# A change to a kernel

A Trainium2 kernel in raw Bass. Each change is traced through the code before it is run; then its result is given, and at the end why.

## The inputs

From the reference program:

~~~python
kernel_name = 'mk_flamingo_gated_d4_seqx_r8_b9ae39'
~~~

The reference program's inputs, by name, type and shape:

~~~text
x: float32 [8, 56, 128]
ctx_1024: float32 [8, 1500, 128]
mask_BxS2_ff1: float32 [8, 1500]
mask_BxS2_bk0: bool [8, 1500]
g_xattn: float32 [4]
g_ffn: float32 [4]
L0_xattn_wq: float32 [128, 128]
L0_xattn_wk: float32 [128, 128]
L0_xattn_wv: float32 [128, 128]
L0_xattn_ln_gamma: float32 [128]
L0_xattn_ln_beta: float32 [128]
L0_xattn_dense_w: float32 [128, 128]
L0_xattn_dense_b: float32 [128]
L0_ffn_w_gate: float32 [512, 128]
L0_ffn_w_up: float32 [512, 128]
L0_ffn_w_down: float32 [128, 512]
L1_xattn_q_w: float32 [128, 128]
L1_xattn_q_b: float32 [128]
L1_xattn_k_w: float32 [128, 128]
L1_xattn_k_b: float32 [128]
L1_xattn_v_w: float32 [128, 128]
L1_xattn_v_b: float32 [128]
L1_xattn_o_w: float32 [128, 128]
L1_xattn_o_b: float32 [128]
L1_ffn_router_w: float32 [16, 128]
L1_ffn_gate_up_w: float32 [16, 128, 256]
L1_ffn_down_w: float32 [16, 128, 128]
L1_ffn_shared_gate_w: float32 [256, 128]
L1_ffn_shared_up_w: float32 [256, 128]
L1_ffn_shared_down_w: float32 [128, 256]
L2_xattn_ln_x_w: float32 [128]
L2_xattn_ln_x_b: float32 [128]
L2_xattn_ln_l_w: float32 [128]
L2_xattn_ln_l_b: float32 [128]
L2_xattn_Wq: float32 [128, 512]
L2_xattn_Wkv: float32 [128, 1024]
L2_xattn_q_scale: float32 [64]
L2_xattn_k_scale: float32 [64]
L2_xattn_Wo: float32 [512, 128]
L2_xattn_ln_o_w: float32 [128]
L2_xattn_ln_o_b: float32 [128]
L2_ffn_w1: float32 [512, 128]
L2_ffn_b1: float32 [512]
L2_ffn_w2: float32 [128, 512]
L2_ffn_b2: float32 [128]
L2_ffn_gamma: float32 [128]
L2_ffn_beta: float32 [128]
L3_xattn_Wv: float32 [128, 128]
L3_xattn_Wk: float32 [128, 128]
L3_xattn_Wq: float32 [128, 128]
L3_xattn_Wo: float32 [128, 128]
L3_xattn_bo: float32 [128]
L3_ffn_gate_w: float32 [8, 128]
L3_ffn_gate_up_w: float32 [8, 1024, 128]
L3_ffn_down_w: float32 [8, 128, 512]
~~~

## The kernel

This version passes the check below. Parts that the changes do not touch are left out, as marked.

~~~python
from contextlib import ExitStack, contextmanager
import numpy as np
import concourse.bass as bass
from concourse import mybir
F32 = mybir.dt.float32
F16 = mybir.dt.float16
BF16 = mybir.dt.bfloat16
U8 = mybir.dt.uint8
ALU = mybir.AluOpType
ACT = mybir.ActivationFunctionType
AX = mybir.AxisListType
D = 128
B = 8
S = 56
N = B * S
NT = 4
TT = N // NT
# ... lines 18 to 21 left out
SP = 64
H16, HD16 = 16, 8
H8, HD8 = 8, 64
I2 = H8 * HD8
FF = 512
# ... lines 27 to 112 left out
class Chain:
    def __init__(self, eng, sem):
        self.eng, self.sem, self.n, self.turns = eng, sem, 0, None
    def step(self, ins):
        ins.then_inc(self.sem, 1)
# ... lines 118 to 120 left out
    def link(self, ins):
        self.step(ins)
# ... lines 123 to 125 left out
        before = self.n
# ... lines 127 to 133 left out
        self.eng, self.sem, self.n = eng, sem, 0
# ... lines 135 to 143 left out
def build(nc, io, out):
    ctx = ExitStack()
    with ctx:
        def sb(name, shape, dt=F32):
            return ctx.enter_context(nc.sbuf_tensor(name, shape, dt))[tuple(slice(0, n) for n in shape)]
        def sem(name):
            return ctx.enter_context(nc.semaphore(name))
# ... lines 151 to 154 left out
        d_att = nc.dram_tensor("d_att", (B, H16, S, HD16), F32).ap()
# ... lines 156 to 239 left out
        y2 = carve([TT, NT, D])
# ... lines 241 to 268 left out
        at0 = carve([S, B, D])
# ... lines 270 to 290 left out
        at[0] = core_end
        clnT_s = [carve([D, 2, CL], F16) for _ in range(2)]
        cln_s = [carve([KP, KT + 1, D]) for _ in range(2)]
        qtT = carve([D, 2, H8, N], F16)
        latT = carve([D, 2, N], F16)
        ctxT = carve([D, H8, N])
        qT2 = ctxT
        sscl = [carve([KP, N]) for _ in range(2)]
        pexp = [carve([KP, N]) for _ in range(2)]
        rnl = carve([S, B, H8])
        at[0] = max(at[0], l1_end)
        m2 = carve([D, H8, D])
        w_kT2 = carve([D, 4, D])
        w_vT2 = carve([D, 4, D])
        w_o2 = carve([D, 4, D])
        w_q2 = carve([D, I2])
        qk_col = carve([D, 2])
        at[0] = core_end
        kst = [carve([D, 4, C], F16) for _ in range(3)]
        v3s = [carve([KP, KT, 192]) for _ in range(2)]
        q3 = arena[:, big_at:big_at + 2 * N].bitcast(F16).rearrange("p (g n) -> p g n", g=4)
        v3c = [arena[0:KP, big2_at + KT * D * p:big2_at + KT * D * p + KT * D].rearrange("p (j d) -> p j d", j=KT) for p in range(2)]
        q_hi = carve([D, N], F16)
        q_lo = carve([D, N], F16)
        qst3 = carve([D, B, 4, 4, S], F16)
        p3 = [carve([KP, 16, S]) for _ in range(2)]
        o3 = carve([D, B, 4, S])
        mx3 = [carve([TT, 2, 4, 3]) for _ in range(2)]
        m3 = carve([TT, 2, 64])
        sm8 = carve([TT, 8, NT, 8])
        wt3 = carve([TT, NT, 8])
        at[0] = core_end
        h3 = [carve([D, 4, N]) for _ in range(2)]
        wh3 = [carve([D, 2, 2 * FF], F16) for _ in range(2)]
        xTh = carve([D, 2, N], F16)
        q_z = wex[0][0:TT, 0:FF].rearrange("p (t d) -> p t d", t=NT)
        q_y = wex[0][0:TT, FF:2 * FF].rearrange("p (t d) -> p t d", t=NT)
        q_xT = wex[1][:, N:2 * N]
        qT0 = arena[:, 28762:28762 + N]
        q_st = wex[1][0:TT, 2 * N:2 * N + 24].rearrange("p (t n) -> p t n", t=NT)
        q_mv = wex[1][0:TT, 2 * N + 24:2 * N + 32].rearrange("p (t n) -> p t n", t=NT)
        q_ve, q_rs, q_nb, q_half = (wex[1][0:TT, 2 * N + 32 + 4 * k:2 * N + 36 + 4 * k] for k in range(4))
        ld_c = [sem(f"context_loaded{i}") for i in range(2)]
        ld_q = sem("queries_loaded")
        q_rows, q_act, q_pe, q_pool = sem("query_norms"), sem("queries_act"), sem("queries_pe"), sem("queries_pool")
        ld_t = [sem(f"turned_context_loaded{i}") for i in range(2)]
        ld_a = [sem(f"first_weights_loaded{i}") for i in range(3)]
        ld_w = sem("weights_loaded")
        a_ready = sem("first_weights_ready")
        st = [sem(f"context_results_stored{i}") for i in range(2)]
        a_full, a_free = sem("act_banks_full"), sem("act_banks_free")
        d_full, d_free = sem("dve_banks_full"), sem("dve_banks_free")
        wsum_in, wsum = sem("weight_sums_ready"), sem("weight_sums_summed")
        w_ready = sem("weights_ready")
        lk_full, lk_taken = sem("later_keys_full"), sem("later_keys_taken")
        lv_full, lv_taken = sem("later_values_full"), sem("later_values_taken")
        l_lo = sem("later_keys_remainders")
        h_used = sem("first_hidden_banks_used")
        ld_x = [sem(f"later_context_loaded{k}") for k in range(4)]
        st_l = [sem(f"later_results_stored{i}") for i in range(SETS)]
        c_var, c_sd = sem("context_variance"), sem("context_deviation")
        l0_var, l0_sd = sem("l0_variance"), sem("l0_deviation")
        l0_kn, l0_kaff = sem("l0_keys_normalised"), sem("l0_keys_affine")
        l0_w, l0_rhs = sem("l0_value_weights"), sem("l0_rhs_ready")
        l0_kp = sem("l0_kprime_ready")
        k_hi_ready, cln_hi = sem("l3_k_hi_ready"), sem("context_hi_ready")
        qt_hi = sem("l2_queries_hi_ready")
        sq_used = sem("l2_squares_used")
        acc_full, acc_used = sem("kv_sums_full"), sem("kv_sums_used")
        rn_sq, rn_sd = sem("l2_key_squares"), sem("l2_key_norms")
        dve_s, pool_s = sem("dve_steps"), sem("pool_steps")
        pe_passed = sem("tensor_waits_passed")
        operand, product = sem("operand_ready"), sem("product_ready")
        to_act, from_act = sem("act_input_ready"), sem("act_output_ready")
        ln_var, ln_rstd = sem("variance_ready"), sem("rstd_ready")
        ctx_done = sem("context_pass_done")
        h_in = [sem(f"hidden_products{m}") for m in range(2)]
        h_rows, h_turned, h_cols = sem("hidden_tile_ready"), sem("hidden_tile_turned"), sem("hidden_tile_copied")
        l0_att = sem("l0_attention_ready")
        l0_blk, l0_kv, l0_num = sem("l0_block_weights"), sem("l0_joined_sums"), sem("l0_numerators")
        l0_st, l0_ld = sem("l0_attention_stored"), sem("l0_attention_loaded")
        l1_ld, l1_zero = sem("l1_loaded"), sem("l1_padding_set")
        l1_kv, l1_ak = sem("l1_keys_values_products"), sem("l1_keys_values_copied")
        l1_k, l1_sr = sem("l1_keys_ready"), sem("l1_scores_read")
        l1_kq, l1_s, l1_m = sem("l1_key_blocks"), sem("l1_scores"), sem("l1_shifted")
        l1_p, l1_t, l1_pt = sem("l1_probs"), sem("l1_probs_transposed"), sem("l1_probsT_ready")
        l1_o, l1_on, l1_ot = sem("l1_out"), sem("l1_out_normalised"), sem("l1_out_transposed")
        l1_done = sem("l1_pair_done")
        ex_ld = [sem(f"expert_loaded{i}") for i in range(2)]
        ex_ldd = [sem(f"expert_down_loaded{i}") for i in range(2)]
        ex_hi, ex_split = sem("expert_weights_hi_ready"), sem("expert_weights_split")
        ex_gu, ex_act, ex_h = sem("expert_gate_up"), sem("expert_activated"), sem("expert_hidden")
        ex_dn, ex_w, ex_acc = sem("expert_down"), sem("expert_weighted"), sem("expert_added")
        ld_m = sem("layer_weights_loaded")
        st_m = sem("latents_stored")
        l2_ld = [sem(f"l2_loaded{i}") for i in range(2)]
        l2_s, l2_sc, l2_p, l2_pv = sem("l2_sim"), sem("l2_scaled"), sem("l2_probs"), sem("l2_pv_tile")
        l2_m = sem("l2_joined_matrices")
        ld_rn = sem("latent_key_norms_loaded")
        l2_zero = sem("l2_queries_zeroed")
        l2_kn = sem("l2_latent_key_norms")
        l2_acc, l2_den = sem("l2_probs_added"), sem("l2_denominators")
        l2_done = sem("l2_batch_done")
        l3_ld = [[sem(f"l3_keys_loaded{i}_{u}") for u in range(2)] for i in range(3)]
        l3_ldv = [sem(f"l3_values_loaded{i}") for i in range(2)]
        l3_pad = sem("l3_pad_loaded")
        l3_v = sem("l3_values_spread")
        l3_q = sem("l3_queries_ready")
        l3_mx = [sem(f"l3_max_sim{r}") for r in range(2)]
        l3_mxd = sem("l3_max_done")
        l3_dg, l3_sh, l3_row = sem("l3_maxima_ready"), sem("l3_maxima_turned"), sem("l3_shift_rows_ready")
        l3_s0 = sem("l3_sim_upper_heads")
        l3_s, l3_p, l3_pv, l3_o = sem("l3_sim"), sem("l3_probs"), sem("l3_pv_tile"), sem("l3_out_copied")
        l3_done = sem("l3_attention_done")
        st_out = sem("out_stored")
        lat_ready, l3_free, out_ready = sem("latents_ready"), sem("l2_memory_free"), sem("out_ready")
        def query_masks(eng, b, src):
            eng.tensor_tensor(qst3[:, b:b + 1].rearrange("p o g h q -> p (o g) h q"),
                              src.unsqueeze(2).broadcast_to([D, 4, 4, S]),
                              gm4.unsqueeze(1).unsqueeze(3).broadcast_to([D, 4, 4, S]), ALU.mult).then_inc(l3_q, 1)
        block = ctx.enter_context(nc.Block())
        def batch(t, b):
            names = "abcd"[:len(t.shape) - 2]
            return t[bass.ds(b, 1)].rearrange("o p " + " ".join(names) + " -> (o p) " + " ".join(names))
        k3_in = d_k3.rearrange("n g e (d s) c -> n (g e d) s c", s=2)
        def later_context(u):
            at = 500 * ((u - 12) % 3)
            return wex[(u - 12) // 3][:, at:at + 500] if u < 18 else arena[:, SQK_AT + 500 * (u - 18):][:, 0:500]
        def keys_taken(u):
            return (a_free, 3 + a_uses(u) + 7) if u < B else (lk_taken, u - B + 1)
        def values_taken(u):
            return (a_free, 3 + a_uses(u) + 8) if u < B else (lv_taken, u - B + 1)
        @block.sync
        def _(sp):
            def load_context(b, p):
                src = io["ctx"][bass.ds(b, 1)].rearrange("o (p j) d -> (o p) j d", j=KT)
                sp.dma_start(c_in[p][0:112], src[0:112]).then_inc(ld_c[p], 16)
                sp.dma_start(c_in[p][112:KP], src[112:KP]).then_inc(ld_c[p], 16)
            def load_turned(b, p):
                sp.dma_start(cT[p].rearrange("p j n -> p (j n)"), batch(io["ctxT"], b)).then_inc(ld_t[p], 16)
            n_first = 4
            first = [[(ident, io["cst"][:, 0:D]),
                      (vec[:, 0:n_first, :], io["vec"][0:n_first].unsqueeze(0).broadcast_to([D, n_first, D]))],
                     [(w_k3, io["L3_wkT"]), (w_l0[:, 0, :], io["L0_wk"]), (w_l0[:, 1, :], io["L0_wv"])],
                     [(w_v3, io["L3_wvT"]), (em, io["mask"].rearrange("b (p j) -> p b j", j=KT)), (w_k2, io["L2_wk"])]]
            for k, loads in enumerate(first):
                for dst, src in loads:
                    sp.dma_start(dst, src).then_inc(ld_a[k], 16)
                if k == 0:
                    sp.dma_start(x, io["x"].rearrange("(t p) d -> p t d", p=TT)).then_inc(ld_q, 16)
                    load_turned(0, 0)
                    sp.dma_start(w_q0, io["L0_wq"]).then_inc(ld_q, 16)
                    load_context(0, 0)
            load_context(1, 1)
            load_turned(1, 1)
            rest = [(wraw, io["wquant"]), (cst[:, D:CST_N], io["cst"][:, D:CST_N]),
                    (vec[:, n_first:, :], io["vec"][n_first:].unsqueeze(0)
                     .broadcast_to([D, len(V128) - n_first, D])),
                    (sel, io["sel"]), (kmask, io["kmask"].rearrange("b (p j) -> p b j", j=KT)),
                    (w_d0, io["L0_wd"]), (w_r3, io["L3_router"]), (w_q3, io["L3_wqT"]),
                    (w_o3, io["L3_woT"]), (qks, io["qks"].unsqueeze(0).broadcast_to([D, 2, HD8])),
                    (b1v, io["b1"].unsqueeze(0).broadcast_to([D, FF])),
                    (gates, io["gates"].unsqueeze(0).broadcast_to([D, 8]))]
            def store_results(b, p, more=True):
                sp.wait_ge(d_free, 6 * b + 3 + 3)
                sp.dma_start(batch(d_cln, b), cln[p].rearrange("p j d -> p (j d)")).then_inc(st[p], 16)
                if more:
                    sp.wait_ge(a_full, a_uses(b) + 8)
                    load_turned(b + 2, p)
                    sp.wait_ge(l0_rhs, b + 1)
                    load_context(b + 2, p)
                if b == B - 1:
                    store_later(b)
                    sp.wait_ge(ctx_done, 1)
                    sp.dma_start(c56T, io["c56T"]).then_inc(l1_ld, 16)
                sp.wait_ge(d_free, 6 * b + 3 + 6)
                sp.dma_start(batch(d_clnT, b), clnT[p]).then_inc(st[p], 16)
                if b < B - 1:
                    store_later(b)
            def load_later(u):
                b, third = UNITS[u]
                sp.dma_start(later_context(u), io["ctxT"][b][:, 500 * third:500 * third + 500]).then_inc(ld_x[(u - 12) // 3], 16)
            def store_later(u):
                (b, third), h = UNITS[u], u % SETS
                sp.wait_ge(l_lo, u + 1)
                sp.dma_start(k3_in[b, :, :, 500 * third:500 * third + 500], late_k3[h]).then_inc(st_l[h], 16)
                sp.wait_ge(*values_taken(u))
                sp.dma_start(batch(d_v3, b)[:, 4 * D * third:4 * D * third + 4 * D], late_v[h]).then_inc(st_l[h], 16)
            portions = {1: rest[0:1], 2: rest[1:2], 3: rest[2:5], 4: rest[5:9], 5: rest[9:12]}
            for b in range(B):
                store_results(b, b % 2, more=b + 2 < B)
                for dst, src in portions.get(b, ()):
                    sp.dma_start(dst, src).then_inc(ld_w, 16)
                if b >= 2:
                    load_later(10 + b)
                if b == 6:
                    for dst, name in ((w_l1, "L1_w"), (w_col1, "L1_cols"), (w_r1, "L1_router")):
# ... lines 488 to 499 stand in the diff
            for u in range(18, 24):
                load_later(u)
            for u in range(13, 24):
                store_later(u)
                if u == 14:
                    sp.wait_ge(lv_full, 14 - B + 1)
                    load_experts1(0, 0)
                if u == 17:
                    sp.wait_ge(lv_full, 17 - B + 1)
                    load_experts1(1, 1)
            sp.wait_ge(lv_full, 23 - B + 1)
            for dst, name in ((w_kT2, "L2_wkT"), (w_vT2, "L2_wvT"), (w_o2, "L2_wo"), (w_q2, "L2_wq"),
                              (qk_col, "qk_cols")):
                sp.dma_start(dst, io[name]).then_inc(ld_m, 16)
            with sp.Fori(0, E1 // G1 // 2 - 1) as i:
                for p in range(2):
                    g = 2 * i + p
                    sp.wait_ge(ex_dn, G1 * (g + 1))
                    load_experts1(g + 2, p)
            sp.wait_ge(lat_ready, 1)
            sp.dma_start(d_lat.rearrange("(t p) d -> p t d", p=TT), y).then_inc(st_m, 16)
            sp.wait_ge(lat_ready, 2)
            sp.dma_start(d_latT, latT).then_inc(st_m, 16)
            sp.wait_ge(st_m, 32)
            def load_keys2(b, p):
                sp.dma_start(clnT_s[p][:, :, 0:C], batch(d_clnT, b)).then_inc(l2_ld[p], 16)
                sp.dma_start(clnT_s[p][:, :, C:CL], d_latT[:, :, bass.ds(b * S, S)]).then_inc(l2_ld[p], 16)
                src = batch(d_cln, b).rearrange("p (j d) -> p j d", j=KT)
                sp.dma_start(cln_s[p][0:112, 0:KT, 0:D], src[0:112]).then_inc(l2_ld[p], 16)
                sp.dma_start(cln_s[p][112:KP, 0:KT, 0:D], src[112:KP]).then_inc(l2_ld[p], 16)
                sp.dma_start(cln_s[p][0:S, KT, 0:D], d_lat[bass.ds(b * S, S), :]).then_inc(l2_ld[p], 16)
            for p in range(2):
                sp.wait_ge(st[p], 32 * (B // 2 + 1))
            for h in range(SETS):
                sp.wait_ge(st_l[h], 32 * 24 // SETS)
            for b in range(2):
                load_keys2(b, b)
            sp.wait_ge(l2_kn, 1)
            sp.dma_start(d_rl.rearrange("(t p) h -> p t h", p=TT), qss[:, 1, :].rearrange("p (t h) -> p t h", t=NT))\
                .then_inc(st_m, 16)
            sp.wait_ge(st_m, 48)
            sp.dma_start(rnl, d_rl.rearrange("(b q) h -> q b h", b=B)).then_inc(ld_rn, 16)
            with sp.Fori(0, B // 2 - 1) as i:
                for p in range(2):
                    b = 2 * i + p
                    sp.wait_ge(l2_pv, (KT + 1) * (b + 1) + 2)
                    load_keys2(b + 2, p)
            def load_keys3(b, p, part):
                cols = (slice(0, 500), slice(500, C))[part]
                src = d_k3[b].rearrange("g e (d s) c -> e s d g c", s=2)
                both = d_k3[b].rearrange("g e r c -> e r g c")
                for hh in range(4):
                    sp.dma_start(kst[p][32 * hh + 8:32 * hh + 24, :, cols], both[hh, :, :, cols]).then_inc(l3_ld[p][part], 16)
                    sp.dma_start(kst[p][32 * hh + 24:32 * hh + 32, :, cols], src[hh, 0, :, :, cols])\
                        .then_inc(l3_ld[p][part], 16)
            def load_values3(b, p):
                src = batch(d_v3, b).rearrange("p (j d) -> p j d", j=KT)
                sp.dma_start(v3c[p][0:112], src[0:112]).then_inc(l3_ldv[p], 16)
                sp.dma_start(v3c[p][112:KP], src[112:KP]).then_inc(l3_ldv[p], 16)
            sp.wait_ge(l3_free, 1)
            for p in range(3):
                for hh in range(4):
                    sp.dma_start(kst[p][32 * hh:32 * hh + 8],
                                 io["pad"][hh % 2]).then_inc(l3_pad, 16)
            for b in range(3):
                for part in range(2):
                    load_keys3(b, b, part)
            sp.wait_ge(l3_free, 2)
            for b in range(2):
                load_values3(b, b)
            for b in range(B - 2):
                if b + 3 < B:
                    sp.wait_ge(l3_s0, KT * b + 4)
                    sp.wait_ge(l3_s, KT * b + 4)
                    load_keys3(b + 3, b % 3, 0)
                sp.wait_ge(l3_v, b + 1)
                load_values3(b + 2, b % 2)
# ... lines 577 to 598 left out
        def _(pe):
# ... lines 600 to 661 left out
                    mm = pe.matmul(ps[0:D, 6 + p, 0:D + 2], kpr[:, j, :], rhs0[:, j, :],
                                   start=(j == 0), stop=(j == KT - 1))
                mm.then_inc(acc_full, 1)
            def l2_keys(turn, p, first_use, tiles=range(KT), bank=0):
                pe.wait_ge(d_free, 6 * turn + 3)
                for j in tiles:
                    k = bank + bank_a(turn, first_use + j)
                    for n, (a, w) in enumerate(((0, 0), (0, 1), (1, 0))):
                        mm = pe.matmul(ps[0:KP, k, :], clnT[p][:, a, KP * j:KP * j + KP], w_k2h[:, w, :],
                                       start=(n == 0), stop=(n == 2))
                    mm.then_inc(a_full, 1)
            def context(b, p, loads, first=False):
                pe.wait_ge(ld_t[p], 16 * loads)
                if first:
                    pe.wait_ge(a_ready, 1)
                for u in range(3):
                    k = bank_d(b, u)
                    for j in range(4):
                        mm = pe.matmul(ps[0:KP, k, D * j:D * j + D], cT[p][:, 4 * u + j, :], w_c,
                                       start=True, stop=True)
                    mm.then_inc(d_full, 1)
                if first:
                    query_rows()
                    pe.wait_ge(ld_a[1], 16 * A_LOADS[1])
                if first:
                    pe.wait_ge(a_ready, 2)
                for u in range(6):
                    k = bank_a(b, u)
                    for j in range(2):
                        mm = pe.matmul(ps[0:KP, k, 256 * j:256 * j + 256], cT[p][:, 2 * u + j, :],
                                       w_l0[:, :, :].rearrange("p a n -> p (a n)"), start=True, stop=True)
                    mm.then_inc(a_full, 1)
                if first:
                    pe.wait_ge(ld_a[2], 16 * A_LOADS[2])
                later_keys(cT[p][:, 0:4, :], bank_a(b, 6)).then_inc(a_full, 1)
                later_values(cT[p][:, 0:4, :], bank_a(b, 7)).then_inc(a_full, 1)
                if not first:
                    l0_sums(b - 1, 1 - p)
                if first:
                    query_columns()
                    pe.wait_ge(a_ready, 3)
                else:
                    l2_keys(b, 1 - p, 8, range(KT // 2))
                pe.wait_ge(d_free, 6 * b + 3 + 3)
                for u in range(3):
                    k = bank_d(b, 3 + u)
                    for j in range(4):
                        mm = pe.transpose(ps[0:D, k, KP * j:KP * j + KP], cln[p][:, 4 * u + j, :],
                                          ident[0:KP, 0:KP])
                    mm.then_inc(d_full, 1)
                if not first and b < B - 1:
                    l2_keys(b, 1 - p, 8, range(KT // 2, KT))
            context(0, 0, 1, first=True)
            for b in range(1, B):
                context(b, b % 2, b // 2 + 1)
            l0_sums(B - 1, 1)
            op.next()
            for b in range(B):
                mm = pe.transpose(ps[0:D, b // 4, D * (b % 4):D * (b % 4) + D], kv_all[:, b, 0:D], ident)
            mm.then_inc(product, 1)
            op.next()
            for b in range(B):
                mm = pe.matmul(ps[0:D, 2 + b // 4, D * (b % 4):D * (b % 4) + D], kvt[:, b, :], w_l0[:, 1, :],
                               start=True, stop=True)
            mm.then_inc(product, 1)
            pe.wait_ge(wsum_in, 2)
            pe.matmul(ps[0:D, 5, 0:5], cs("mean"), mw, start=True, stop=True).then_inc(wsum, 1)
            pe.wait_ge(acc_used, B + 2)
            later(8)
            for b in range(B):
                if b in (0, 3):
                    pe.wait_ge(l0_kv, 1 + b // 3)
                mm = pe.matmul(ps[0:S, 2 + b // 3, 144 * (b % 3):144 * (b % 3) + 144], qT0[:, S * b:S * b + S], kvs[:, b, :],
                               start=True, stop=True)
                if b in (2, 5, 7):
                    mm.then_inc(l0_num, 1)
            pe.wait_ge(l1_ld, L1_LOADS * 16)
            pe.matmul(ps[0:D, 1, 0:N], w_l1[:, 1, :], c56T, start=True, stop=True).then_inc(l1_kv, 1)
# ... lines 740 to 749 stand in the diff
            l2_keys(B, 1, 0, range(KT // 2, KT), bank=3)
            def head_parity(w, r):
                return w.rearrange("p (h r d) -> p r h d", r=2, d=HD16)[:, r]
            for r in range(2):
                pe.matmul(ps[SP * r:SP * r + S, 2, :], cs("mean", 1)[:, 0:S],
                          head_parity(vec[0:1, V128.index("L1_vb"), :], r).unsqueeze(1).broadcast_to([1, B, 8, HD16]),
                          start=True, stop=False, skip_group_check=True)
            for b in range(B):
                for r in range(2):
                    mm = pe.matmul(ps[SP * r:SP * r + S, 2, 64 * b:64 * b + 64], c56T[:, S * b:S * b + S],
                                   head_parity(w_l1[:, 2, :], r), start=False, stop=True, skip_group_check=True)
                    if b == B - 1:
                        mm.then_inc(l1_kv, 1)
            def quantised_ffn(n, first, n_first, second):
                op.next()
                zps = ps[0:D, 0, 0:256].bitcast(BF16)
                for t in range(NT):
                    mm = pe.transpose(zps[:, TT * t:TT * t + TT], zq[:, t, :], ident_h[0:TT, 0:TT])
                mm.then_inc(product, 1)
                op.next()
                for t in range(NT):
                    if n == 0 and t == NT - 1:
                        pe.wait_ge(h_used, 1)
                    for m in range(n_first):
                        pe.matmul(ps[0:TT, h_bank(n, t, m), :], zqT[:, TT * t:TT * t + TT], wquant[:, first + m, :],
                                  start=True, stop=True).then_inc(h_in[m], 1)
                if n == 0:
                    later(13, 14)
                else:
                    keep_clock(26, 7)
                def turn_hidden(t):
                    pe.wait_ge(h_rows, NT * n + t + 1)
                    hps = ps[0:D, 4 + t % 2, 0:256].bitcast(BF16)
                    for c in range(4):
                        mm = pe.transpose(hps[:, TT * c:TT * c + TT], hq[:, t, D * c:D * c + D],
                                          ident_h[0:TT, 0:TT])
                    mm.then_inc(h_turned, 1)
                turn_hidden(0)
                for t in range(NT):
                    if t + 1 < NT:
                        turn_hidden(t + 1)
                    pe.wait_ge(h_cols, NT * n + t + 1)
                    for c in range(4):
                        mm = pe.matmul(ps[0:TT, 2, D * t:D * t + D], hqT[:, c, TT * t:TT * t + TT],
                                       wquant[:, second, D * c:D * c + D], start=(c == 0), stop=(c == 3))
                mm.then_inc(product, 1)
            later(10, 11, 12)
            pe.wait_ge(w_ready, 1)
            pe.wait_ge(l1_ak, 3)
            pe.wait_ge(a_free, a_uses(B) + 3 + KT)
            quantised_ffn(0, 0, 2, 2)
            later(15, 16, 17, 18)
            op.next()
            transposes(z, 0)
            op.next()
            pe.matmul(ps[0:D, 1, 0:N], w_l1[:, 0, :], xT, start=True, stop=True).then_inc(product, 1)
            op.next()
            pe.matmul(ps[0:D, 2, 0:N], cs("rot"), q1T[:, 0:N], start=True, stop=True).then_inc(product, 1)
            later(19)
            op.next()
            def scores1(i):
                pe.wait_ge(l1_kq, i + 1)
                if i:
                    pe.wait_ge(l1_sr, i)
                for e in range(2):
                    at = (2 * i + e) * S
                    for half in range(2):
                        mm = pe.matmul(ps[64 * e:64 * e + 64, half, :], q1T[:, at:at + 64],
                                       kblk[i % 2][:, e, 8 * half:8 * half + 8, :].rearrange("p h s -> p (h s)"),
                                       start=True, stop=True)
                mm.then_inc(l1_s, 1)
            def turn_probs1(i):
                pe.wait_ge(l1_p, i + 1)
                for h in range(8):
                    mm = pe.transpose(ps[0:D, 2 + 2 * (i % 2) + h // 4, D * (h % 4):D * (h % 4) + D],
                                      pr1[i % 2][:, 2 * h:2 * h + 2, :].rearrange("p r s -> p (r s)"), ident)
                mm.then_inc(l1_t, 1)
            def out1(i):
# ... lines 828 to 923 left out
            def sim2(b, p, t):
# ... lines 925 to 928 left out
                for n, (a, q) in enumerate(((0, 0), (0, 1), (1, 0))):
# ... lines 930 to 1009 left out
            def sim3(b, t):
# ... lines 1011 to 1013 left out
                for g in range(4):
                    for r in range(2):
                        rows = slice(64 * r, 64 * r + 64)
# ... lines 1017 to 1061 left out
            for k, names in enumerate((("numA", "numB"), ("denA", "denB"))):
                parts = [(cs(names[0])[:, D * h:D * h + D], o3[:, :, h, :]) for h in range(3)]
                parts += [(cs(names[1]), o3[:, :, 3, :])]
                for n, (w, o) in enumerate(parts):
# ... lines 1066 to 1077 left out
            def gate_up3(e, p, c):
                for m in range(2):
                    at = FF * m + D * c
                    for n, (a, w) in enumerate(((0, 0), (1, 0), (0, 1))):
# ... lines 1082 to 1107 left out
        def _(act):
# ... lines 1109 to 1136 left out
            def context(b, p, loads, first=False, more=True):
                if first:
                    act.wait_ge(ld_q, 32)
                    act.wait_ge(q_rows, 1)
                    for t in range(NT):
                        ins = act.activation(q_z[:, t, :], x[:, t, :], ACT.Identity, bias=q_nb[:, t:t + 1],
                                             scale=q_rs[:, t:t + 1])
                    ins.then_inc(q_act, 1)
# ... lines 1145 to 1147 left out
                if first:
                    act.wait_ge(q_rows, 2)
                    for t in range(NT):
                        ins = act.activation(q_y[:, t, :], ps[0:TT, 7, D * t:D * t + D], ACT.Identity,
                                             bias=q_nb[:, t:t + 1], scale=q_rs[:, t:t + 1])
                    ins.then_inc(q_act, 1)
# ... lines 1154 to 1183 left out
            for ms in (range(0, 3), range(3, 5)):
                for m in ms:
                    ins = act.activation(arena[:, FF * (m % 3):FF * (m % 3) + FF], wraw[:, m, :], ACT.Abs,
                                         accum_out=mw[:, m:m + 1])
                ins.then_inc(wsum_in, 1)
# ... lines 1189 to 1196 left out
            for r in range(2):
                act.wait_ge(l1_kv, 3 + r)
                rows = slice(SP * r, SP * r + S)
# ... lines 1200 to 1287 left out
            def shift_rows3(b):
                act.wait_ge(l3_sh, b + 1)
                for r, heads in ((0, slice(0, 2)), (64, slice(2, 4))):
# ... lines 1291 to 1334 left out
        def _(pool):
# ... lines 1336 to 1390 left out
            def key_blocks(i):
                for e in range(2):
                    at = (2 * i + e) * S
                    ins = pool.tensor_tensor(kblk[i % 2][:, e, :, 0:S], k1T[:, at:at + S].unsqueeze(1)
                                             .broadcast_to([D, 16, S]), cs("hmask").unsqueeze(2)
                                             .broadcast_to([D, 16, S]), ALU.mult)
                    if e == 0:
                        ch.link(ins)
                ins.then_inc(l1_kq, 1)
# ... lines 1400 to 1412 left out
            def add_expert(e, p):
                pool.wait_ge(ex_w, e + 3)
                pool.tensor_tensor(y2, y2, big[:, :, D * p:D * p + D], ALU.add).then_inc(ex_acc, 1)
            rsqrt()
            ch.link(pool.memset(y2, 0.0))
# ... lines 1418 to 1422 left out
            with pool.Fori(0, B // 2) as i:
                for p in range(2):
                    b = 2 * i + p
                    for t in range(KT + 1):
# ... lines 1427 to 1429 left out
                        if t == 0:
                            pool.wait_ge(l2_den, b + 1)
                            ins = pool.tensor_tensor(psum2[p], pexp[(t + p) % 2],
                                                     cs("mean", KP)[:, 0:1].broadcast_to([KP, N]), ALU.mult)
                        else:
                            pool.wait_ge(l2_acc, n + 2)
                            ins = pool.tensor_tensor(psum2[p][0:rows], psum2[p][0:rows], pexp[(t + p) % 2][0:rows],
                                                     ALU.add)
                        ins.then_inc(l2_acc, 1)
# ... lines 1439 to 1465 left out
            ch.link(pool.memset(y2, 0.0))
# ... lines 1467 to 1470 left out
        def _(dve):
# ... lines 1472 to 1560 left out
            def rounded_weights(some):
                ch.sync()
                ch.step(dve.tensor_scalar(wraw[:, some], wraw[:, some], MAGIC, -1.0, ALU.subtract, ALU.max))
            def quantised_weights(some):
                ch.sync()
                dve.tensor_scalar(wquant[:, some], wraw[:, some], 1.0, None, ALU.min).then_inc(w_ready, 1)
# ... lines 1567 to 1618 left out
            def context(b, p, loads, first=False, more=True):
# ... lines 1620 to 1623 left out
                for j in range(KT):
                    if j % 4 == 0:
                        dve.wait_ge(d_full, 6 * b + j // 4 + 1)
                    ins = dve.scalar_tensor_tensor(cln[p][:, j, :], ps[0:KP, 3 + j // 4, D * (j % 4):D * (j % 4) + D],
                                                   sm[:, 6, j:j + 1], spread("L2_xb", KP, 1)[:, 0, :],
                                                   ALU.mult, ALU.add)
                    if j % 4 == 3:
                        ins.then_inc(d_free, 1)
# ... lines 1632 to 1641 left out
                for half in range(1 if more else 2):
                    n_units = 6 if more else 3
                    dve.wait_ge(a_free, a_uses(b) + 3 + n_units * (half + 1))
                    some = slice(2 * n_units * half, 2 * n_units * (half + 1))
                    ch.step(dve.tensor_reduce(sm[:, 10, :].rearrange("p (j a) -> p j a", a=2)[:, some], sq0[:, some],
                                              AX.X, ALU.add))
                ch.sync()
                dve.tensor_scalar(sm[:, 7, :], sm[:, 10, :], 1.0 / D, 1e-6, ALU.mult, ALU.add)\
                    .then_inc(l0_var, 1)
                if first:
                    key_weights()
                else:
                    l0_take(b - 1, 1 - p)
                dve.wait_ge(l0_sd, b + 1)
                ch.link(dve.reciprocal(sm[:, 9, :], sm[:, 8, :]))
                r = sm[:, 9, :].rearrange("p (j a) -> p j a", a=2)
                tt(sm[:, 11, 0:n], r[:, :, 1], em2[:, b, :], ALU.mult)\
                    .then_inc(l0_w, 1)
                tt(kn, kraw, r[:, :, 0:1].broadcast_to([KP, KT, D]), ALU.mult).then_inc(l0_kn, 1)
                if not more:
                    dve.wait_ge(l0_kn, b + 2)
                    ch.link(tt(kn, kn, spread("L0_g", KP, KT), ALU.mult))
                    ch.link(tt(kn, kn, spread("L0_b", KP, KT), ALU.add))
                    dve.tensor_scalar(kpr, kn, 0.0, 1e-6, ALU.max, ALU.add).then_inc(l0_kp, 1)
                if not first:
                    l2_norms(b, 8, range(KT // 2))
                turned_remainders(b, p, range(3 if more else 1))
                if not first and more:
                    l2_norms(b, 8, range(KT // 2, KT))
            def turned_remainders(b, p, units):
                for u in units:
                    dve.wait_ge(cln_hi, 3 * b + u + 1)
                    tt(clnT[p][:, 1, 500 * u:500 * u + 500], ps[0:D, 3 + u, 0:500],
                       clnT[p][:, 0, 500 * u:500 * u + 500], ALU.subtract).then_inc(d_free, 1)
            def query_norm(src, eps):
                for t in range(NT):
                    ch.step(dve.bn_stats(q_st[:, t, :], src(t)))
                ch.sync()
                for t in range(NT):
                    ch.step(dve.bn_aggr(q_mv[:, t, :], q_st[:, t, :]))
                ch.sync()
                dve.tensor_scalar(q_ve, q_mv[:, :, 1], eps, None, ALU.add).then_inc(ln_var, 1)
                rstd_in.next()
                dve.scalar_tensor_tensor(q_nb, q_mv[:, :, 0], -1.0, q_rs, ALU.mult, ALU.mult).then_inc(q_rows, 1)
            ch.link(dve.memset(q_half, -0.5))
            dve.wait_ge(ld_q, 32)
            query_norm(lambda t: x[:, t, :], 1e-5)
            statistics(0, 0, 1)
            l0_weights()
            context(0, 0, 1, first=True)
            for b in range(1, B):
                context(b, b % 2, b // 2 + 1, more=b < B - 1)
            l0_take(B - 1, 1)
            dve.wait_ge(acc_used, B + 2)
            dve.nop().then_inc(ctx_done, 1)
            dve.nop().then_inc(operand, 1)
            turned_remainders(B - 1, 1, range(1, 3))
            ch.link(dve.memset(nhalf, -0.5))
            product_in.next()
            dve.tensor_copy(kvt.rearrange("p b n -> p (b n)"), ps[0:D, 0:2, :].rearrange("p k n -> p (k n)"))\
                .then_inc(operand, 1)
            dve.wait_ge(l0_blk, 1)
            ch.step(tt(ktmp, cs("blk").unsqueeze(1).broadcast_to([D, B, D]),
                       kv_all[:, :, D + 1:D + 2].broadcast_to([D, B, D]), ALU.mult))
            ch.step(tt(kvs[:, :, D:D + 16], cs("hmask").unsqueeze(1).broadcast_to([D, B, 16]),
                       kv_all[:, :, D:D + 1].broadcast_to([D, B, 16]), ALU.mult))
            ch.sync()
            product_in.next()
            for k in range(2):
                some = slice(4 * k, 4 * k + 4)
                ch.link(tt(kvs[:, some, 0:D], ps[0:D, 2 + k, :].rearrange("p (b n) -> p b n", b=4),
                           w_q0.unsqueeze(1).broadcast_to([D, 4, D]), ALU.mult))
                tt(kvs[:, some, 0:D], kvs[:, some, 0:D], ktmp[:, some], ALU.add).then_inc(l0_kv, 1)
            weight_scales()
            for m in range(3):
                scaled_weights(m)
            rounded_weights(slice(0, 3))
            for k in range(3):
                n = 3 if k < 2 else 2
                dve.wait_ge(l0_num, k + 1)
                src = ps[0:S, 2 + k, 0:144 * n].rearrange("p (b n) -> p b n", n=144)
                r = rd0[:, 3 * k:3 * k + n]
                ch.link(dve.tensor_scalar(r, src[:, :, D:D + 16], 1e-6, None, ALU.add))
                ch.link(dve.reciprocal(r, r))
# ... lines 1726 to 1732 stand in the diff
            ch.link(tt(k1T, k1T, cs("cosk"), ALU.mult))
            tt(k1T, k1T, xT3, ALU.add).then_inc(l1_k, 1)
            ch.step(dve.memset(q1T[:, N:N + 8], 0.0))
            small_weights()
            l2_norms(B - 1, 8, range(KT // 2, KT))
            l2_norms(B, 0, range(KT // 2))
            turned(xT2, 2)
            key_biases()
            product_in.next()
            ch.link(tt(y, ps[0:TT, 0, :].rearrange("p (t n) -> p t n", t=NT), spread("L0_db"), ALU.add))
            layernorm(y, y, 1e-6, "L0_g", "L0_b")
            act_in.next()
            residual(0, y)
            for p in range(2):
                dve.wait_ge(st[p], 32 * (B // 2 + 1))
            layernorm(x, z, 1e-5)
            quantise(z, y, zq, ((2, 0), (3, 1)))
            product_in.next()
            dve.tensor_copy(zqT, ps[0:D, 0, 0:256].bitcast(BF16)[:, 0:N]).then_inc(operand, 1)
            l2_norms(B, 0, range(KT // 2, KT))
            dve.wait_ge(sq_used, KT * B + SQ)
            rn_flat = rn[:, :, :, :].rearrange("p b t h -> p (b t h)")
            dve.tensor_scalar(rn_flat, rn_flat, 1e-24, None, ALU.max).then_inc(rn_sq, 1)
            for t in range(NT):
                dve.wait_ge(h_in[1], t + 1)
                act_in.next()
                ch.link(dve.scalar_tensor_tensor(big2[:, t, :], ps[0:TT, h_bank(0, t, 1), :], acol[:, 3, t:t + 1],
                                                 big[:, t, :], ALU.mult, ALU.mult))
                if t == 0:
                    dve.nop().then_inc(h_used, 1)
                ch.step(dve.tensor_reduce(acol[:, 0, t:t + 1], big2[:, t, :], AX.X, ALU.max,
                                          apply_absolute_value=True))
            ch.sync()
            def down(scale_row, bias=None):
                product_in.next()
                for t in range(NT):
                    src = ps[0:TT, 2, D * t:D * t + D]
                    if bias:
                        ch.step(dve.scalar_tensor_tensor(y[:, t, :], src, acol[:, scale_row, t:t + 1],
                                                         spread(bias)[:, t, :], ALU.mult, ALU.add))
                    else:
                        ch.step(dve.tensor_scalar(y[:, t, :], src, acol[:, scale_row, t:t + 1], None, ALU.mult))
                ch.sync()
            quantise(big2, big3, hq, ((4, 2),), ffn=0)
            down(4)
            residual(4, y)
            layernorm(x, z, 1e-5)
            signal(operand)
            turned(xT, 0)
            product_in.next()
            q1 = q1T[:, 0:N]
            dve.tensor_scalar(q1, ps[0:D, 1, 0:N], w_col1[:, 0:1], None, ALU.add).then_inc(operand, 1)
            product_in.next()
            ch.step(tt(xT3, ps[0:D, 2, 0:N], cs("sinq"), ALU.mult))
            ch.link(tt(q1, q1, cs("cosq"), ALU.mult))
            tt(q1, q1, xT3, ALU.add).then_inc(operand, 1)
            def shift1(i):
                sc = sc1[i % 2]
                dve.wait_ge(l1_s, i + 1)
                if i > 1:
                    dve.wait_ge(l1_p, i - 1)
                tt(sc.rearrange("p (k h) s -> p k h s", k=2), ps[:, 0:2, :]
                   .rearrange("p k (h s) -> p k h s", h=8),
                   cs("causal").unsqueeze(1).unsqueeze(1).broadcast_to([D, 2, 8, SP]), ALU.add).then_inc(l1_sr, 1)
                dve.wait_ge(l1_sr, i + 1)
                ch.link(dve.tensor_reduce(m1[:, 0, :], sc, AX.X, ALU.max))
                tt(sc, sc, over(m1[:, 0, :], [D, 16, SP]), ALU.subtract).then_inc(l1_m, 1)
            def normalise1(i):
                dve.wait_ge(l1_o, i + 1)
                if i:
                    dve.wait_ge(l1_ot, i)
                outs = ps[:, 6, 0:8 * 36].rearrange("p (h e r n) -> p e h r n", h=8, e=2, r=2)
                for e in range(2):
                    rows = slice(64 * e, 64 * e + 64)
                    ch.step(dve.reciprocal(m1[rows, 1, :].rearrange("p (h r) -> p h r", r=2), outs[rows, e, :, :, HD16]))
                ch.sync()
                for e in range(2):
                    rows = slice(64 * e, 64 * e + 64)
                    r1 = m1[rows, 1, :].rearrange("p (h r) -> p h r", r=2)
                    ins = tt(o1[rows].rearrange("p (h r d) -> p h r d", h=8, r=2), outs[rows, e, :, :, 0:HD16],
                             r1.unsqueeze(3).broadcast_to([64, 8, 2, HD16]), ALU.mult)
                    if e == 0:
                        ch.step(ins)
                ins.then_inc(l1_on, 1)
# ... lines 1817 to 1853 left out
            def weigh_last(k, e, weight, first):
                dve.wait_ge(ex_acc, first + e + 2)
                residual(k, y2)
# ... lines 1857 to 1940 left out
            def batch2(b, p, first=False):
                for t in range(KT + 1):
# ... lines 1943 to 1947 left out
                    if first and t == 6:
                        rounded_weights(slice(3, 5))
                    if first and t == 8:
                        quantised_weights(slice(3, 5))
# ... lines 1952 to 2055 left out
def kernel(**inputs):
# ... lines 2057 to 2067 left out
    io = {
# ... lines 2069 to 2085 left out
        "L3_wvT": a["L3_xattn_Wv"].T.reshape(D, H16, HD16)[:, SLOT_HEAD].reshape(D, D),
# ... lines 2087 to 2119 left out
~~~

## The check

Each version is built for the chip and then run in the instruction-level simulator with its race detector on. The run must end, and the outputs must be finite and agree with the reference within bounds. A version can fail by a data race, a semaphore race, a deadlock, NaN or inf, wrong values, a read of memory that it has not written, or a refusal by the build. The simulator fills memory that was never written with NaN and refuses most reads of bytes that still belong to an earlier tile.

## Change 1, to the kernel above

~~~diff
--- before.py
+++ after.py
@@ -488,12 +488,15 @@
                         sp.dma_start(dst, io[name]).then_inc(l1_ld, 16)
             def load_experts1(g, p):
                 sp.dma_start(wex[p][:, 0:G1 * 3 * D], batch(io["L1_ex"], g)).then_inc(ex_ld[p], 16)
-            sp.wait_ge(l0_att, 1)
-            sp.dma_start(d_att.rearrange("b h n e -> n (b h) e"), at0.rearrange("n b (h e) -> n (b h) e", h=H16))\
-                .then_inc(l0_st, 16)
-            sp.wait_ge(l0_st, 16)
-            sp.dma_start(y2, d_att.rearrange("b h n e -> (b h n e)").rearrange("(t p d) -> p t d", p=TT, d=D))\
-                .then_inc(l0_ld, 16)
+            for k in range(3):
+                some = slice(3 * k, min(3 * k + 3, B))
+                sp.wait_ge(l0_att, k + 1)
+                sp.dma_start(d_att[some].rearrange("b h n e -> n (b h) e"),
+                             at0[:, some].rearrange("n b (h e) -> n (b h) e", h=H16)).then_inc(l0_st, 16)
+            att_rows = d_att.rearrange("b h n e -> (b h n e)").rearrange("(t p d) -> p t d", p=TT, d=D)
+            for k, some in enumerate((slice(0, 3), slice(3, NT))):
+                sp.wait_ge(l0_st, 16 * (k + 2))
+                sp.dma_start(y2[:, some], att_rows[:, some]).then_inc(l0_ld, 16)
             for u in range(8, 13):
                 store_later(u)
             sp.wait_ge(rn_sq, 1)
@@ -740,10 +743,10 @@
             pe.wait_ge(l1_ak, 1)
             pe.matmul(ps[0:D, 0, 0:N], cs("rot"), k1T, start=True, stop=True).then_inc(l1_kv, 1)
             later(9)
-            pe.wait_ge(l0_att, 1)
+            pe.wait_ge(l0_att, 3)
             l2_keys(B - 1, 0, 8, range(KT // 2, KT), bank=3)
             l2_keys(B, 1, 0, range(KT // 2), bank=3)
-            pe.wait_ge(l0_ld, 16)
+            pe.wait_ge(l0_ld, 32)
             transposes(y2, 2)
             op.next()
             by_tokens(xT2, w_d0[:, :], 0)
@@ -1726,7 +1729,7 @@
                 ins = tt(at0[:, 3 * k:3 * k + n].rearrange("p b (h e) -> p b h e", e=8),
                          src[:, :, 0:D].rearrange("p b (h e) -> p b h e", e=8),
                          r.unsqueeze(3).broadcast_to([S, n, 16, 8]), ALU.mult)
-            ins.then_inc(l0_att, 1)
+                ins.then_inc(l0_att, 1)
             quantised_weights(slice(0, 3))
             dve.wait_ge(l1_kv, 2)
             ch.step(tt(xT3, ps[0:D, 0, 0:N], cs("sink"), ALU.mult))
~~~

### Trace

Step 1. The hunks in order.
- Sync queue: one store at0 -> d_att and one load d_att -> y2 become three stores (batches 0-2, 3-5, 6-7) after l0_att 1, 2, 3. Two loads follow (y2 tiles 0-2, then tile 3) after l0_st 32 and 48. Semaphores: l0_att, l0_st, l0_ld.
- Tensor queue: `pe.wait_ge(l0_att, 1)` becomes 3 and `pe.wait_ge(l0_ld, 16)` becomes 32. This touches the l2_keys calls from bank 3 and the transposes of y2.
- Vector queue: `ins.then_inc(l0_att, 1)` moves inside the k loop, giving three increments instead of one.

Step 2. l0_att. The vector loop is `for k in range(3)`, with n = 3, 3, 2. At k=0 it writes at0[:, 0:3], at k=1 at0[:, 3:6], at k=2 at0[:, 6:8], and each product now carries one increment. These come from one engine whose queue is strict FIFO. Does value k+1 therefore mean that slice k is written? Each increment sits on the producing instruction, so it fires on completion, and only that engine raises the semaphore in the printed lines. The wait `sp.wait_ge(l0_att, k + 1)` therefore covers the slice that its store reads. The two printed consumers, on the sync and tensor queues, were both updated. Whether a left-out line also waits on l0_att cannot be seen.

Step 3. Store shapes. For k=0, `some` = 0:3; for k=1, 3:6; for k=2, slice(6, min(9, 8)) = 6:8. The destination `d_att[some].rearrange("b h n e -> n (b h) e")` is 56 x 48 x 8 for the first two and 56 x 32 x 8 for the last. The source `at0[:, some]` gives 56 x (3·16) x 8, then 56 x (2·16) x 8. The shapes match, and b and h still merge: on the DRAM side b's step 16·56·8 is 16 times h's step 56·8, and on the SBUF side 128 is 16 times 8. The partition stays in dim 0. The three stores cover batches 0 to 7 once each, with no overlap.

Step 4. Load ranges. One batch of d_att holds 16·56·8 = 7168 elements, which is 56 rows of 128. A y2 tile is TT = 112 rows, so it holds two batches. Tiles 0-2 are rows 0 to 335, hence batches 0 to 5, which are exactly stores 0 and 1. Tile 3 is batches 6 and 7, which is store 2. The intent is thus that the first load needs stores 0 and 1, and the second needs store 2. `slice(3, NT)` is 3:4, one tile. Both loads together fill y2.

Step 5. The tensor side of y2. `pe.wait_ge(l0_ld, 32)` asks for the sum of both loads, 16 + 16, and no other printed DMA raises l0_ld. The full total can be met only when both have landed, so the transposes of y2 are covered.

Step 6. PSUM banks. The vector loop reads banks 2, 3 and 4 through `src = ps[0:S, 2 + k, ...]`. The l2_keys calls with bank=3 write from bank 3 up. Could the tensor queue reach those banks while the third product still reads bank 4? The wait is now l0_att 3, and the third increment comes from the product that reads bank 4. That order is the same as the one the single increment gave before.

Step 7. l0_st. The lines are three stores `.then_inc(l0_st, 16)`, then `sp.wait_ge(l0_st, 16 * (k + 2))`. Walked on the sync queue:
- wait l0_att 1, issue store 0 (+16);
- wait l0_att 2, issue store 1 (+16);
- wait l0_att 3, issue store 2 (+16);
- wait l0_st 32, issue load of tiles 0-2;
- wait l0_st 48, issue load of tile 3.

Is the value 32 reached only by stores 0 and 1? All three stores have been issued before this wait, and no wait on l0_st stands between them. The waits on l0_att order only the vector products; they say nothing about when an earlier store lands.

Step 8. Consequence of step 7. The Trainium skill, on DMA Bandwidth & Descriptors, states that a DMA's +16 is made of separate increments from up to 16 engines, and that two DMAs in flight on one semaphore can let a wait pass before the earlier has landed. It also states that on HWDGE, which the sync queue uses, the sequencer writes the remaining 16 − k at once when only k engines take part.

The slowest dimension here is 56 partitions on each side, so the largest k ≤ 16 that divides both is 14 and two counts arrive immediately per store. With store 0 complete (16), store 2 complete (16) and store 1 unfinished, the count is already at least 32. A mixture such as 14 + 8 + 10 also meets it. Completion on an issuing engine is not FIFO by the same page, so the queue's order cannot close this.

Step 9. Does any other line save it? The first load reads d_att batches 0 to 5, which stores 0 and 1 write. Apart from l0_st ≥ 32, nothing printed ties the load to their completion. Store 2 is not ordered after that wait, since it stands before it. The wait can therefore be met by different increments. The unordered read of DRAM behind it is the same fault seen as data. The old code had one store and waited for its whole 16, so the ambiguity is new. The second wait, 48, is the full total of three stores and is sound.

Step 10. Remaining places. Do the first load's y2 bytes get written earlier than before? The load still stands behind l0_att 3 on the same queue, so every at0 product is complete, as before. No wait is unsatisfiable: l0_att reaches 3, l0_st reaches 48 and l0_ld reaches 32, and neither the sync nor the vector queue waits on the other's later work here. No deadlock appears. The final store reads at0 under its own increment.

Step 11. Weighing. Ranges, shapes, PSUM order and totals close. The fault left is `sp.wait_ge(l0_st, 32)` with 48 counts in flight on one semaphore. On this structure it holds whatever the timing, because the third store is always issued before the wait and nothing ties it to follow. The race detector should name it as a wait that different increments can meet. An unordered read of d_att is the runner-up label. In the simulator the values might well come out right, but the detector judges order. The forecast is a semaphore race.

Verdict before the run: it fails with a semaphore race (chance of passing: 7 in 100).

### Result

The version failed with a semaphore race.

~~~text
SemaphoreRace: SP (I-192) waits for semaphore $173 l0_attention_stored >= 32, which can be met by SP (I-186) (incremented it to 16), SP (I-188) (incremented it to 32) and also by SP (I-188) (incremented it to 32), SP (I-190) (incremented it to 48): on hardware the wait may pass after either.
~~~

## Trying a fix

Steps 7 to 9 found this: I-192 is the wait for 32 on `l0_attention_stored`; I-186, I-188 and I-190 are the three stores. The third store must be issued only after the first two have landed. A wait there needs no new semaphore and keeps the split loads.

~~~diff
--- before.py
+++ after.py
@@ -492,4 +492,6 @@
                 some = slice(3 * k, min(3 * k + 3, B))
                 sp.wait_ge(l0_att, k + 1)
+                if k == 2:
+                    sp.wait_ge(l0_st, 32)
                 sp.dma_start(d_att[some].rearrange("b h n e -> n (b h) e"),
                              at0[:, some].rearrange("n b (h e) -> n (b h) e", h=H16)).then_inc(l0_st, 16)
~~~

Before the third store only 32 counts have been issued, so the new wait needs both earlier stores whole. The third store's increments follow the counted ones, so the later wait for 32 is safe too, and 48 remains the full total. No deadlock arises, and `y2` is still loaded behind `l0_att` 3. The remaining risk is a left-out wait on `l0_att`, `l0_st` or `l0_ld` that still uses an old total. A pass is likely. Chance of passing: 88 in 100.

The patched version passed the check.

The run confirms that the fault is gone in the simulator; the patched version was not run on a chip. The cause says "must be issued only after the first two have landed"; a semaphore of its own for the third store would also do. So the patch cures the fault with more order than needed: it gives up the third store's overlap with the first two, and keeps the split loads.

## Why change 1 failed

The rule is on the Trainium skill's DMA page: DMAs in flight that share one semaphore can meet a wait before the earlier one has landed, and completion is not FIFO per issuing engine. Before the change there was one store, and its whole 16 was awaited. By that page a chip could be harmed too: the load could read batches of `d_att` not yet stored (not run).

The trace in hindsight. Steps 7 and 8 decided it: three stores issued, no wait on `l0_st` between them, and 32 reachable without one of the first two. The message's second pair leaves out the first store, where step 8's example leaves out store 1.

The patched version keeps the three `l0_att` increments and passed, which settles the doubt about left-out waiters on `l0_att` for the simulator only.

To carry over. When one DMA is split into several that share a semaphore, check each wait below the full total of what has been issued: it does not say which DMAs landed, unless the later ones were issued only after the counted ones had been waited for, as in the patch. A load that needs particular ones is safe with their own semaphores, with a wait for them before the next DMA on that semaphore is issued, or with a wait for the full total of what has been issued.
